# A change to a kernel

A Trainium2 kernel in Tile for eight cores. Each change is traced through the code before it is run; then its result is given, and at the end why.

## The inputs

From the reference program:

~~~python
kernel_name = 'mk_adj_resnorm_d2_adj_r2_9dc927'
~~~

The reference program's inputs, by name, type and shape, before any split over the cores:

~~~text
x: bfloat16 [4096, 128]
adj: bfloat16 [4096, 4096]
L0_gnn_gat_W: bfloat16 [3, 128, 128]
L0_gnn_gat_a: bfloat16 [3, 256, 1]
L0_gnn_edge_Wih: bfloat16 [384, 128]
L0_gnn_edge_Whh: bfloat16 [384, 128]
L0_gnn_edge_bih: bfloat16 [384]
L0_gnn_edge_bhh: bfloat16 [384]
L0_gnn_node_Wih: bfloat16 [384, 128]
L0_gnn_node_Whh: bfloat16 [384, 128]
L0_gnn_node_bih: bfloat16 [384]
L0_gnn_node_bhh: bfloat16 [384]
L1_gnn_W: bfloat16 [128, 128]
~~~

## The kernel

This version passes the check below.

~~~python
from contextlib import ExitStack
import concourse.bass as bass
from bass_rust import RuntimeValue
from concourse import mybir
from concourse.masks import make_identity
BF = mybir.dt.bfloat16
F32 = mybir.dt.float32
ALU = mybir.AluOpType
AF = mybir.ActivationFunctionType
AX = mybir.AxisListType
PSUM = bass.MemoryType.PSUM
N, H, NH = 4096, 128, 3
RPC = N // 8
NT = RPC // 128
NJ = N // 128
KW = 32
HK = NH * KW
STEP = 64.0
SIG = 11.0
SHIFT = 34.74771391695638
FLOOR = 2.1e-14
TWO66 = float(2 ** 66)
EPS = 1e-5
SPAN = (KW - 1) * STEP + 56.0
MASKED = -9e15
def plan_tiles(n_y, n_p):
    ys = [int((k + 0.3) * (NJ - 4) / n_y) for k in range(n_y)]
    rest = [j for j in range(NJ) if j not in ys]
    gap = (len(rest) - 5) / n_p
    pls = [rest[1 + int(k * gap)] for k in range(n_p)]
    kinds = {j: "Y" if j in ys else ("P" if j in pls else "S") for j in range(NJ)}
    lat = 0.15
    act, dve, pool, pe = 0.3, 2.4, 0.0, 3.0
    steps = []
    e_q = list(rest)
    t_ready, bank_free = [], [1.0] * NH
    l_q = list(ys)
    y_q = []
    m_s, m_p = [], []
    es_free, ep_free = [0.0] * 3, [0.0] * 3
    left = NJ * NH
    while left:
        cand = []
        if e_q:
            j = e_q[0]
            fr = ep_free if kinds[j] == "P" else es_free
            if fr:
                cand.append((max(act, fr[0]), 0, "E", j))
        if m_p:
            cand.append((max(pool, m_p[0][0]), 1, "MP", m_p[0][1]))
        dv = []
        if m_s:
            dv.append((max(dve, m_s[0][0]), 0, "MS", m_s[0][1]))
        if y_q:
            dv.append((max(dve, y_q[0][0]), 0 if len(m_s) < 2 else 1, "Y", y_q[0][1]))
        if dv:
            dv.sort(key=lambda c: (c[0], c[1] if c[2] == "Y" else 0.5))
            cand.append((dv[0][0], 2, dv[0][2], dv[0][3]))
        pv = []
        if l_q and len(bank_free) == NH:
            pv.append((max(pe, bank_free[-1]), 0, "L", l_q[0]))
        if t_ready:
            t_ready.sort()
            pv.append((max(pe, t_ready[0][0]), 1, "N", t_ready[0][1]))
        if pv:
            pv.sort(key=lambda c: (c[0], c[1]))
            cand.append((pv[0][0], 3, pv[0][2], pv[0][3]))
        cand.sort(key=lambda c: (c[0], c[1]))
        t, _, k, v = cand[0]
        if k == "E":
            e_q.pop(0)
            (ep_free if kinds[v] == "P" else es_free).pop(0)
            for h in range(NH):
                steps.append(("E", v, h))
            act = t + 3 * 0.571
            (m_p if kinds[v] == "P" else m_s).append((act + lat, v))
        elif k == "MP":
            m_p.pop(0)
            steps.append(("M", v, 0))
            pool = t + 3.05
            ep_free.append(pool + lat)
            t_ready += [(pool + lat, (v, h)) for h in range(NH)]
        elif k == "MS":
            m_s.pop(0)
            steps.append(("M", v, 0))
            dve = t + 0.87
            es_free.append(dve + lat)
            t_ready += [(dve + lat, (v, h)) for h in range(NH)]
        elif k == "Y":
            y_q.pop(0)
            steps.append(("Y",) + v)
            dve = t + 0.602
            bank_free.append(dve + lat)
            t_ready.append((dve + lat, v))
        elif k == "L":
            l_q.pop(0)
            bank_free.clear()
            steps.append(("L", v, 0))
            pe = t + 0.38
            y_q += [(pe + lat, (v, h)) for h in range(NH)]
        else:
            t_ready.pop(0)
            steps.append(("N",) + v)
            pe = t + 0.265
            left -= 1
    return kinds, steps
def input_shard_spec():
    return {}
def kernel(tc, ins, outs):
    nc = tc.nc
    out = outs[0]
    adj, x = ins["adj"], ins["x"]
    pid = nc.partition_id()
    groups = [list(range(8))]
    kinds, steps = plan_tiles(12, 10)
    with ExitStack() as ctx:
        cst = ctx.enter_context(tc.tile_pool(name="cst", bufs=1))
        big = ctx.enter_context(tc.tile_pool(name="big", bufs=1))
        ps = ctx.enter_context(tc.tile_pool(name="ps", bufs=1, space=PSUM))
        ctx.enter_context(tc.manual_schedule())
        ph1 = ExitStack()
        natp = ph1.enter_context(tc.tile_pool(name="natp", bufs=1))
        def bank(b, nm, shape=(128, RPC), dt=F32):
            return ps.tile(list(shape), dt, tag=f"b{b}", name=nm)
        xb = [big.tile([128, 4, 128], BF, name=f"xb{r}") for r in range(8)]
        nat = [natp.tile([128, NT, 512], BF, name=f"nat{r}") for r in range(8)]
        def load_x(r, eng):
            blk = (pid + r) % 8
            eng.dma_start(out=xb[r][:], in_=x[bass.ds(blk * 512, 512), :].rearrange("(p t) h -> p t h", t=4))
        def load_adj(r, eng):
            blk = (pid + r) % 8
            return eng.dma_start(out=nat[r][:], in_=adj[bass.ds(pid * RPC, RPC), bass.ds(blk * 512, 512)].rearrange("(p t) c -> p t c", t=NT))
        rows = cst.tile([18, 128], BF, name="rows")
        gw = cst.tile([128, NH, 128], BF, name="gw")
        wn = cst.tile([128, 13, 128], BF, name="wn")
        epst = cst.tile([128, 1], F32, name="epst")
        scr = cst.tile([128, 1], F32, name="scr")
        load_x(0, nc.sync)
        load_adj(0, nc.sync)
        load_adj(1, nc.sync)
        load_x(1, nc.sync)
        load_adj(2, nc.sync)
        load_adj(3, nc.sync)
        nc.scalar.dma_start(out=rows[0:6, :], in_=ins["L0_gnn_gat_a"][:, :, :].rearrange("h (s f) o -> (h s) (f o)", s=2))
        nc.scalar.dma_start(out=gw[:], in_=ins["L0_gnn_gat_W"][:, :, :].rearrange("h k m -> k h m"))
        nc.vector.memset(epst[:], EPS)
        nc.scalar.activation(scr[:], epst[:], AF.Sign)
        for k, nm in enumerate(["edge_bih", "edge_bhh", "node_bih", "node_bhh"]):
            nc.scalar.dma_start(out=rows[6 + 3 * k:9 + 3 * k, :], in_=ins["L0_gnn_" + nm][:].rearrange("(g f) -> g f", g=3))
        idb = cst.tile([128, 128], BF, name="idb")
        idf = cst.tile([128, 128], F32, name="idf")
        nid = cst.tile([128, 128], BF, name="nid")
        kst = cst.tile([128, KW], F32, name="kst")
        ckp = cst.tile([128, KW], F32, name="ckp")
        onesb = cst.tile([128, 1], BF, name="onesb")
        make_identity(nc, idb[:])
        nc.gpsimd.iota(kst[:], [[1, KW]], base=0, channel_multiplier=0, allow_small_or_imprecise_dtypes=True)
        nc.vector.tensor_copy(idf[:], idb[:])
        nc.vector.tensor_scalar(nid[:], idb[:], -1.0, 1.0, ALU.mult, ALU.add)
        nc.vector.memset(onesb[:], 1.0)
        nc.vector.tensor_scalar(ckp[:], kst[:], STEP, SHIFT, ALU.mult, ALU.add)
        idv = idb[0:HK, 0:HK].rearrange("p (h k) -> p h k", h=NH)
        Dm = cst.tile([HK, NH, KW], BF, name="Dm")
        nc.gpsimd.memset(Dm[:], 0.0)
        nc.gpsimd.tensor_copy(Dm[:, :, 1:KW], idv[:, :, 0:KW - 1])
        nc.gpsimd.tensor_tensor(Dm[:, :, 0:KW - 1], Dm[:, :, 0:KW - 1], idv[:, :, 0:KW - 1], ALU.subtract)
        pk0 = cst.tile([HK, 1], F32, name="pk0")
        k31 = cst.tile([HK, 1], F32, name="k31")
        neg1 = cst.tile([HK, 1], F32, name="neg1")
        nc.vector.memset(neg1[:], -1.0)
        nc.vector.tensor_reduce(pk0[:], idv[:, :, 0], AX.X, ALU.add)
        nc.vector.tensor_reduce(k31[:], idv[:, :, KW - 1], AX.X, ALU.add)
        nc.vector.tensor_scalar(k31[:], k31[:], -1.0, 1.0, ALU.mult, ALU.add)
        hmk = cst.tile([HK, NH], F32, name="hmk")
        nc.gpsimd.memset(hmk[:], 0.0)
        for h in range(NH):
            nc.gpsimd.memset(hmk[32 * h:32 * h + 32, h:h + 1], 1.0)
        hmb = cst.tile([HK, NH], BF, name="hmb")
        nc.gpsimd.tensor_scalar(hmb[:], hmk[:], k31[:], None, ALU.mult)
        colp = bank(0, "colp", (128, 1024), BF)
        nc.tensor.transpose(colp[:, 0:6], rows[0:6, :], idb[0:6, 0:6])
        gwp = bank(2, "gwp", (128, 1024), BF)
        for h in range(NH):
            nc.tensor.transpose(gwp[:, h * 128:(h + 1) * 128], gw[:, h, :], idb[:])
        xtp = bank(1, "xtp", (128, 1024), BF)
        for t in range(4):
            nc.tensor.transpose(xtp[:, t * 128:(t + 1) * 128], xb[0][:, t, :], idb[:])
        acol = cst.tile([128, 6], BF, name="acol")
        nc.vector.tensor_copy(acol[:], colp[:, 0:6])
        gwT = cst.tile([128, NH, 128], BF, name="gwT")
        nc.vector.tensor_copy(gwT[:].rearrange("p a b -> p (a b)"), gwp[:, 0:384])
        xT = cst.tile([128, 512], BF, name="xT")
        nc.scalar.copy(xT[:], xtp[:, 0:512])
        wap = bank(3, "wap", (128, 6))
        for h in range(NH):
            nc.tensor.matmul(wap[:, 2 * h:2 * h + 2], lhsT=gwT[:, h, :], rhs=acol[:, 2 * h:2 * h + 2], start=True, stop=True)
        wab = cst.tile([128, 2, 6], BF, name="wab")
        nc.vector.tensor_copy(wab[:, 0, :], wap[:])
        nc.vector.tensor_tensor(wab[:, 1, :], wap[:], wab[:, 0, :], ALU.subtract)
        up = bank(4, "up", (128, NT, 12))
        for t in range(NT):
            nc.tensor.matmul(up[:, t, :], lhsT=xT[:, t * 128:(t + 1) * 128], rhs=wab[:].rearrange("p a b -> p (a b)"), start=True, stop=True)
        u32 = cst.tile([128, NT, 6], F32, name="u32")
        uo = cst.tile([128, NT, 2, 6], BF, name="uo")
        nc.vector.tensor_reduce(u32[:], up[:].rearrange("p t (a s) -> p t s a", a=2), AX.X, ALU.add)
        nc.vector.tensor_copy(uo[:, :, 0, :], u32[:])
        u_last = nc.vector.tensor_tensor(uo[:, :, 1, :], u32[:], uo[:, :, 0, :], ALU.subtract)
        ub_all = cst.tile([128, 16, NT * 12], BF, name="ub_all")
        with tc.collective(replica_groups=groups, shared_outs=[ub_all[:]], sems=1) as cc:
            (recv,) = cc.sems
            src = uo[:].rearrange("p t a b -> p (t a b)")
            inc = cc.remote_dma_broadcast_einops(ub_all[:, 0:8, :], src, remote_sem=recv, repeat="R p f -> S p R f")
            inc += cc.remote_dma_broadcast_einops(ub_all[:, 8:16, :], src, remote_sem=recv, repeat="R p f -> S p R f")
            cc.wait_inc(recv, inc, acquire=[ub_all[:]])
        ub = cst.tile([128, NJ, 12], BF, name="ub")
        for r in range(4, 8):
            d = load_adj(r, nc.sync)
            if r == 4:
                tc.add_manual_dep(d.ins, u_last.ins.name, mybir.DependencyInfo(mybir.DependencyClass.Sync, mybir.DependencyReason.DATA), reason="keep the queue short until u is sent")
        for r in range(2, 8):
            load_x(r, nc.sync)
        for k, nm in enumerate(["edge_Wih", "edge_Whh", "node_Wih", "node_Whh"]):
            nc.sync.dma_start(out=wn[:, 3 * k:3 * k + 3, :], in_=ins["L0_gnn_" + nm][:, :].rearrange("(p g) f -> p g f", g=3))
        nc.sync.dma_start(out=wn[:, 12, :], in_=ins["L1_gnn_W"][:, :])
        At = [big.tile([128, 2, RPC], BF, name=f"At{q}") for q in range(NJ // 2)]
        Pt = [natp.tile([128, 2, RPC], BF, name=f"Pt{q}") for q in range(NJ // 2)]
        mn = cst.tile([128, NJ // 2], F32, name="mn")
        def At_(jt):
            return At[jt // 2][:, jt % 2, :]
        def Pt_(jt):
            return Pt[jt // 2][:, jt % 2, :]
        dnm = cst.tile([128, NT, 128], F32, name="dnm")
        dn = cst.tile([128, NT], F32, name="dn")
        dnp1 = cst.tile([128, NT], F32, name="dnp1")
        dnh = cst.tile([128, NT], BF, name="dnh")
        pu = bank(5, "pu", (128, NT, 12))
        def gather_u(r):
            for jj in range(4):
                jt = 4 * r + jj
                for t in range(NT):
                    nc.tensor.matmul(pu[:, t, :], lhsT=Pt_(jt)[:, t * 128:(t + 1) * 128], rhs=ub[:, jt, :], start=(jt == 0 and t == 0), stop=(jt == NJ - 1), skip_group_check=True)
        nsp = bank(4, "nsp")
        def gather_x(j0, j1):
            for jt in range(j0, j1):
                nc.tensor.matmul(nsp[:], lhsT=xb[jt // 4][:, jt % 4, :], rhs=At_(jt), start=(jt == 0), stop=(jt == NJ - 1))
        for r in range(8):
            natv = nat[r][:].rearrange("p t (q s) -> p t s q", s=4)
            if r == 0:
                for t in range(NT):
                    sq = natv[:, t, t, :]
                    nc.vector.tensor_tensor(dnm[:, t, :], sq, idb[:], ALU.mult)
                    nc.vector.tensor_tensor(sq, sq, nid[:], ALU.mult)
            for s in range(2):
                q = 2 * r + s
                tp = bank(q % 4, f"atp{q}", (128, 2, 512), BF)
                for b in range(2):
                    for t in range(NT):
                        nc.tensor.transpose(tp[:, b, t * 128:(t + 1) * 128], natv[:, t, 2 * s + b, :], idb[:])
                nc.vector.tensor_scalar(At[q][:], tp[:], 1.0, None, ALU.mult, ALU.min, accum_out=mn[:, q:q + 1])
                if q % 2 == 0 or q % 4 == 1:
                    nc.scalar.activation(Pt[q][:], tp[:], AF.Sign)
                else:
                    nc.vector.tensor_scalar(Pt[q][:], At[q][:], 0.0, None, ALU.is_gt)
            if r == 1:
                nc.vector.tensor_copy(ub[:].rearrange("p j c -> p (j c)"), ub_all[:].rearrange("p a b -> p (a b)")[:, bass.ds(pid * (NT * 12), NJ * 12)])
            if r == 3:
                nc.vector.tensor_reduce(dn[:], dnm[:], AX.X, ALU.add)
                nc.vector.tensor_scalar(dnp1[:], dn[:], 1.0, None, ALU.add)
                nc.vector.tensor_copy(dnh[:], dn[:])
            if 2 <= r < 7:
                gather_u(r - 2)
            if r == 7:
                gather_u(5)
                gather_u(6)
            if 3 <= r < 7:
                gather_x(2 * r - 6, 2 * r - 4)
        gather_u(7)
        e_own = cst.tile([128, NT, 4], F32, name="e_own")
        etmp = cst.tile([128, NT, NH], F32, name="etmp")
        mn1 = cst.tile([128, 1], F32, name="mn1")
        nc.vector.tensor_reduce(mn1[:], mn[:], AX.X, ALU.min)
        nc.vector.tensor_scalar(e_own[:, :, 3:4].rearrange("p t c -> p (t c)"), mn1[:].to_broadcast([128, NT]), 0.0, -1e30, ALU.is_lt, ALU.mult)
        nc.vector.tensor_reduce(etmp[:], pu[:].rearrange("p t (a h s) -> p s t h a", a=2, s=2)[:, 0], AX.X, ALU.add)
        nc.vector.scalar_tensor_tensor(e_own[:, :, 0:NH], etmp[:], 0.2, etmp[:], ALU.mult, ALU.max)
        e_all = cst.tile([128, 16, NT * 4], F32, name="e_all")
        with tc.collective(replica_groups=groups, shared_outs=[e_all[:]], sems=1) as cc:
            (recv,) = cc.sems
            src = e_own[:].rearrange("p t s -> p (t s)")
            inc = cc.remote_dma_broadcast_einops(e_all[:, 0:8, :], src, remote_sem=recv, repeat="R p f -> S p R f")
            inc += cc.remote_dma_broadcast_einops(e_all[:, 8:16, :], src, remote_sem=recv, repeat="R p f -> S p R f")
            cc.wait_inc(recv, inc, acquire=[e_all[:]])
        wT = cst.tile([128, 13, 128], BF, name="wT")
        for k in range(4):
            tp = bank((6, 1, 3, 7)[k], f"wtp{k}", (128, 1024), BF)
            for g in range(3):
                nc.tensor.transpose(tp[:, g * 128:(g + 1) * 128], wn[:, 3 * k + g, :], idb[:])
            if k == 0:
                nc.tensor.transpose(tp[:, 384:512], wn[:, 12, :], idb[:])
            nc.vector.tensor_copy(wT[:, 3 * k:3 * k + 3, :].rearrange("f a b -> f (a b)").rearrange("f (p g) -> f g p", g=3), tp[:, 0:384].rearrange("f (g p) -> f g p", g=3))
            if k == 0:
                nc.scalar.copy(wT[:, 12, :], tp[:, 384:512])
        gather_x(8, 14)
        mp = bank(2, "mp", (128, 1024), BF)
        nc.tensor.transpose(mp[:, 512:530], rows[:], idb[0:18, 0:18])
        for t in range(NT):
            nc.tensor.transpose(mp[:, t * 128:(t + 1) * 128], dnh[:, t:t + 1].to_broadcast([128, 128]), idb[:])
        bia = cst.tile([128, 12], F32, name="bia")
        nc.scalar.copy(bia[:], mp[:, 518:530])
        dnb = cst.tile([128, RPC], BF, name="dnb")
        nc.scalar.copy(dnb[:], mp[:, 0:512])
        brz = cst.tile([128, 2, 2], F32, name="brz")
        for g in range(2):
            nc.gpsimd.tensor_tensor(brz[:, g, :], bia[:, 6 * g:6 * g + 2], bia[:, 6 * g + 3:6 * g + 5], ALU.add)
        efl = e_all[:].rearrange("p a b -> p (a b)")
        em1 = cst.tile([128, NH + 1], F32, name="em1")
        emx = cst.tile([128, NH], F32, name="emx")
        nc.vector.tensor_reduce(em1[:, 0:NH], efl[:, 0:128].rearrange("p (j h) -> p h j", h=4)[:, 0:NH], AX.X, ALU.max)
        emp = bank(0, "emp", (128, 4, 128))
        for h in range(NH):
            nc.tensor.transpose(emp[:, h, :], em1[:, h:h + 1].to_broadcast([128, 128]), idf[:])
        hnp = bank(1, "hnp")
        nc.tensor.matmul(hnp[:], lhsT=wT[:, 11, :], rhs=xT[:], start=True, stop=True)
        hep = bank(3, "hep")
        nc.tensor.matmul(hep[:], lhsT=wT[:, 5, :], rhs=xT[:], start=True, stop=True)
        hn = cst.tile([128, RPC], BF, name="hn")
        he = cst.tile([128, RPC], BF, name="he")
        nc.scalar.activation(hn[:], hnp[:], AF.Identity, bias=bia[:, 11:12])
        nc.scalar.activation(he[:], hep[:], AF.Identity, bias=bia[:, 5:6])
        wgi = cst.tile([128, NH, 3, 128], BF, name="wgi")
        wgps = []
        for h in range(NH):
            wp = bank((2, 6, 7)[h], f"wgp{h}", (128, 384))
            nc.tensor.matmul(wp[:], lhsT=gwT[:, h, :], rhs=wT[:, 6:9, :].rearrange("p a b -> p (a b)"), start=True, stop=True)
            wgps.append(wp)
        nc.scalar.copy(wgi[:, 1].rearrange("p a b -> p (a b)"), wgps[1][:])
        gather_x(14, 22)
        dg = cst.tile([128, NT, 128], BF, name="dg")
        ej = cst.tile([128, NJ, 4], F32, name="ej")
        nc.vector.tensor_copy(ej[:].rearrange("p a b -> p (a b)"), efl[:, bass.ds(pid * (NT * 4), 8 * NT * 4)])
        nc.vector.tensor_reduce(emx[:], emp[:, 0:NH, :], AX.X, ALU.max)
        epj = ej[:, :, 0:NH]
        xe = cst.tile([128, NJ, NH], F32, name="xe")
        nc.vector.tensor_tensor(xe[:], epj, emx[:].unsqueeze(1).to_broadcast([128, NJ, NH]), ALU.subtract)
        sw = bank(6, "sw", (HK, RPC))
        wpool = ph1.enter_context(tc.tile_pool(name="wpool", bufs=4))
        wTy, args, wws, wtps = {}, {}, {}, {}
        CH = [(0, 2), (2, 4)] + [(4 * c, 4 * c + 4) for c in range(1, 8)]
        nC = len(CH)
        def w_arg(c):
            j0, j1 = CH[c]
            n = (j1 - j0) * NH
            arg = args[c] = wpool.tile([128, 4 * NH, KW], F32, tag="arg", name=f"arg{c}")
            xec = xe[:, j0:j1, :].rearrange("p j h -> p (j h)")
            nc.vector.tensor_tensor(arg[:, 0:n], xec.unsqueeze(2).to_broadcast([128, n, KW]), ckp[:].unsqueeze(1).to_broadcast([128, n, KW]), ALU.add)
            nc.vector.tensor_scalar(arg[:, 0:n], arg[:, 0:n], SHIFT, None, ALU.min)
        def w_exp(c):
            n = (CH[c][1] - CH[c][0]) * HK
            ww = wws[c] = wpool.tile([128, 4, HK], BF, tag="ww", name=f"ww{c}")
            nc.scalar.activation(ww[:].rearrange("p j k -> p (j k)")[:, 0:n], args[c][:].rearrange("p j k -> p (j k)")[:, 0:n], AF.Exp)
        def w_mm(c):
            j0, j1 = CH[c]
            yj = [jt for jt in range(j0, j1) if kinds[jt] == "Y"]
            if yj:
                wtps[c] = bank((3, 5)[c % 2], f"wyp{c}", (128, 1024), BF)
            for jt in range(j0, j1):
                nc.tensor.matmul(sw[:], lhsT=wws[c][:, jt - j0, :], rhs=Pt_(jt), start=(jt == 0), stop=(jt == NJ - 1))
            for k, jt in enumerate(yj):
                nc.tensor.transpose(wtps[c][0:HK, k * 128:(k + 1) * 128], wws[c][:, jt - j0, :], idb[:])
        def w_tab(c):
            j0, j1 = CH[c]
            yj = [jt for jt in range(j0, j1) if kinds[jt] == "Y"]
            if yj:
                wT4 = big.tile([HK, len(yj), 128], BF, name=f"wT4_{c}")
                nc.scalar.activation(wT4[:].rearrange("p a b -> p (a b)"), wtps[c][0:HK, 0:len(yj) * 128], AF.Copy, scale=1.0 / TWO66)
                for k, jt in enumerate(yj):
                    wTy[jt] = wT4[:, k, :]
        flg = cst.tile([128, 1], mybir.dt.int32, name="flg")
        def range_flag():
            lo = cst.tile([128, 1], F32, name="lo")
            hi = cst.tile([128, 1], F32, name="hi")
            nc.vector.tensor_reduce(em1[:, NH:NH + 1], efl[:, 0:128], AX.X, ALU.min)
            nc.tensor.transpose(emp[:, NH, :], em1[:, NH:NH + 1].to_broadcast([128, 128]), idf[:])
            nc.vector.tensor_reduce(hi[:], emx[:], AX.X, ALU.max)
            nc.vector.tensor_reduce(lo[:], emp[:, NH, :], AX.X, ALU.min)
            nc.vector.tensor_scalar(flg[:], hi[:], lo[:], SPAN, ALU.subtract, ALU.is_gt)
        for c in range(nC + 2):
            if c < nC:
                w_arg(c)
                w_exp(c)
                w_mm(c)
                if c == 3:
                    range_flag()
            if c in (1, 2):
                nc.scalar.copy(wgi[:, 2 * (c - 1)].rearrange("p a b -> p (a b)"), wgps[2 * (c - 1)][:])
            if c >= 2:
                w_tab(c - 2)
        eb = cst.tile([128, NJ, NH], F32, name="eb")
        nc.vector.tensor_scalar(eb[:], xe[:], SIG, None, ALU.subtract)
        gather_x(22, 24)
        nsT = cst.tile([128, RPC], BF, name="nsT")
        ind = cst.tile([HK, RPC], BF, name="ind")
        nc.vector.tensor_scalar(ind[:], sw[:], FLOOR, None, ALU.is_le)
        nc.scalar.activation(scr[:], epst[:], AF.Sigmoid)
        kr = bank(5, "kr", (128, 2, NT, NH))
        for t in range(NT):
            nc.tensor.matmul(kr[:, 0, t, :], lhsT=ind[:, t * 128:(t + 1) * 128], rhs=hmb[:], start=True, stop=True)
        ohp = bank(7, "ohp", (HK, RPC))
        nc.tensor.matmul(ohp[:], lhsT=Dm[:].rearrange("p h k -> p (h k)"), rhs=ind[:], start=True, stop=True)
        krb = cst.tile([128, NT, NH], BF, name="krb")
        nc.vector.tensor_copy(krb[:], kr[:, 0])
        l01 = bank(0, "l01", (128, 2, RPC), BF)
        l2 = bank(1, "l2", (128, RPC), BF)
        lsb = [l01[:, 0, :], l01[:, 1, :], l2[:]]
        for h in range(NH):
            for t in range(NT):
                nc.tensor.transpose(lsb[h][:, t * 128:(t + 1) * 128], krb[:, t, h:h + 1].to_broadcast([128, 128]), idb[:])
        gather_x(24, 28)
        OH = cst.tile([HK, RPC], BF, name="OH")
        nc.vector.tensor_scalar(OH[:], ohp[:], pk0[:], None, ALU.add)
        S1 = cst.tile([HK, RPC], F32, name="S1")
        nc.vector.scalar_tensor_tensor(S1[:], sw[:], 1e-14, OH[:], ALU.max, ALU.mult)
        ph1.close()
        late = ctx.enter_context(tc.tile_pool(name="late", bufs=1))
        ph2 = ExitStack()
        wk = ph2.enter_context(tc.tile_pool(name="wk", bufs=1))
        flr = nc.alloc_registers("unsafe")
        def load_flag(*engines):
            for reg in flr.handles:
                if reg.engine in engines:
                    nc.reg_load(reg, flg[0:1, 0:1])
        load_flag(mybir.EngineType.Pool, mybir.EngineType.SP)
        srow = kr[:, 1]
        for t in range(NT):
            nc.tensor.matmul(srow[:, t, :], lhsT=S1[:, t * 128:(t + 1) * 128], rhs=hmk[:], start=True, stop=True)
        rS = cst.tile([128, NT, NH], F32, name="rS")
        rH = cst.tile([128, NT, NH], BF, name="rH")
        rL = cst.tile([128, NT, NH], BF, name="rL")
        def inv_steps(n):
            if n == 0:
                nc.vector.tensor_scalar(rS[:], srow, NH / TWO66, None, ALU.mult)
            elif n == 1:
                nc.vector.reciprocal(rS[:], rS[:])
            elif n == 2:
                nc.vector.tensor_copy(rH[:], rS[:])
            elif n == 3:
                nc.vector.tensor_tensor(rL[:], rS[:], rH[:], ALU.subtract)
        na = [bank(3 + h, f"na{h}") for h in range(NH)]
        nyb = nE = 0
        Ts, Es = {}, {}
        cnt = {}
        nN = {h: 0 for h in range(NH)}
        depth = {"TS": 4, "TY": 4, "TP": 3, "ES": 3, "EP": 3}
        yps = {}
        YB = (2, 6, 7)
        rSb = late.tile([128, NH, RPC], F32, name="rSb")
        def slot(cls, nm):
            i = cnt.get(cls, 0)
            cnt[cls] = i + 1
            return wk.tile([128, NH, RPC], BF, tag=f"{cls}{i % depth[cls]}", name=f"{cls}_{nm}")
        er = cst.tile([128, RPC], BF, name="er")
        ez = cst.tile([128, RPC], BF, name="ez")
        en = cst.tile([128, RPC], BF, name="en")
        ed = cst.tile([128, RPC], BF, name="ed")
        dE = cst.tile([128, RPC], BF, name="dE")
        nDV = nL = 0
        nEt = sum(1 for k, _, _ in steps if k == "E")
        tail_dv = None
        egate = {}
        def edge_gates():
            pr, pz = bank(YB[0], "epr"), bank(YB[1], "epz")
            for k, pp in ((0, pr), (1, pz)):
                nc.tensor.matmul(pp[:], lhsT=wT[:, 3 + k, :], rhs=xT[:], start=True, stop=False)
                nc.tensor.matmul(pp[:], lhsT=wT[:, k, :], rhs=nsT[:], start=False, stop=True)
            pi = bank(0, "epi")
            nc.tensor.matmul(pi[:], lhsT=wT[:, 2, :], rhs=nsT[:], start=True, stop=False)
            nc.scalar.activation(er[:], pr[:], AF.Sigmoid, bias=brz[:, 0, 0:1])
            nc.scalar.activation(ez[:], pz[:], AF.Sigmoid, bias=brz[:, 0, 1:2])
            rb = [bank(b, f"rb{h}") for h, b in enumerate((1, YB[2], YB[0]))]
            for h in range(NH):
                for t in range(NT):
                    for m, rr in enumerate((rH, rL)):
                        nc.tensor.matmul(rb[h][:, t * 128:(t + 1) * 128], lhsT=rr[:, t, h:h + 1].to_broadcast([128, 128]), rhs=idb[:], start=(t == 0 and m == 0), stop=(m == 1), skip_group_check=True)
            for h in range(NH):
                nc.scalar.copy(rSb[:, h, :], rb[h][:])
            return pi
        nLt = sum(1 for k, _, _ in steps if k == "L")
        nYt = NH * nLt
        nY = 0
        for kd, jt, h in steps:
            if kd == "E":
                if h == 0:
                    Es[jt] = slot("E" + kinds[jt], jt)
                nc.scalar.activation(Es[jt][:, h, :], lsb[h], AF.Sigmoid, bias=eb[:, jt, h:h + 1], scale=STEP)
                nE += 1
            elif kd == "L":
                for hh in range(NH):
                    yps[jt, hh] = bank(YB[hh], f"y{jt}_{hh}")
                for hh in range(NH):
                    nc.tensor.matmul(yps[jt, hh][:], lhsT=wTy[jt][32 * hh:32 * hh + 32, :], rhs=OH[32 * hh:32 * hh + 32, :], start=True, stop=True)
                nL += 1
                if nL == 1:
                    gather_x(28, NJ)
                    nc.scalar.copy(nsT[:], nsp[:])
            elif kd == "Y":
                if h == 0:
                    Ts[jt] = slot("TY", jt)
                nc.vector.tensor_tensor(Ts[jt][:, h, :], yps[jt, h][:], At_(jt), ALU.mult)
            elif kd == "M":
                Ts[jt] = slot("T" + kinds[jt], jt)
                eng = nc.gpsimd if kinds[jt] == "P" else nc.vector
                eng.tensor_tensor(Ts[jt][:], Es[jt][:], At_(jt).unsqueeze(1).to_broadcast([128, NH, RPC]), ALU.mult)
            else:
                nc.tensor.matmul(na[h][:], lhsT=xb[jt // 4][:, jt % 4, :], rhs=Ts[jt][:, h, :], start=(nN[h] == 0), stop=(nN[h] == NJ - 1))
                nN[h] += 1
            nY += kd == "Y"
            if tail_dv is None and nE == nEt and nY == nYt:
                pi = edge_gates()
                tail_dv = nDV
            if kd == "Y" or (kd == "M" and kinds[jt] == "S"):
                inv_steps(nDV)
                nDV += 1
                if nDV == 12:
                    load_flag(mybir.EngineType.PE, mybir.EngineType.DVE)
                if tail_dv is not None and nDV == tail_dv + 2:
                    nc.vector.tensor_tensor(ed[:], he[:], er[:], ALU.mult)
                    nc.tensor.matmul(pi[:], lhsT=idb[:], rhs=ed[:], start=False, stop=True)
                    nc.scalar.activation(en[:], pi[:], AF.Tanh, bias=bia[:, 2:3])
        nab = cst.tile([128, NH, RPC], BF, name="nab")
        for t in range(NT):
            nc.gpsimd.tensor_scalar(dg[:, t, :], idb[:], dnp1[:, t:t + 1], None, ALU.mult)
        for h in range(NH):
            nc.vector.tensor_tensor(nab[:, h, :], na[h][:], rSb[:, h, :], ALU.mult)
        ph2.close()
        def exact():
            with tc.tile_pool(name="ex1", bufs=1) as sp:
                eS = sp.tile([128, NJ, 6], F32, name="eS")
                ubs = sp.tile([128, NJ, 6, 2], BF, name="ubs")
                ubv = ub[:].rearrange("p j (c s) -> p j c s", s=2)
                for s in range(2):
                    nc.vector.tensor_copy(ubs[:, :, :, s], ubv[:, :, :, 1 - s])
                with tc.tile_pool(name="ex2", bufs=1) as sq, tc.For_i(0, 8, 1) as i:
                    blk = (pid + i) % 8
                    full = sq.tile([128, 8, NT, 512], BF, name="full")
                    for r in range(8):
                        nc.sync.dma_start(out=full[:, r], in_=adj[bass.ds(blk * 512, 512), bass.ds(((pid + r) % 8) * 512, 512)].rearrange("(p t) c -> p t c", t=NT))
                    fv = full[:].rearrange("p r t (q s) -> p r t s q", s=4)
                    for t in range(NT):
                        sqr_ = fv[:, bass.ds(i, 1), t, t, :].rearrange("p a q -> p (a q)")
                        nc.vector.tensor_tensor(sqr_, sqr_, nid[:], ALU.mult)
                    pe = bank(5, "xpe", (128, NT, 12))
                    for jt in range(NJ):
                        tp = bank(jt % 2, f"xtp{jt}", (128, RPC), BF)
                        for t in range(NT):
                            nc.tensor.transpose(tp[:, t * 128:(t + 1) * 128], fv[:, jt // 4, t, jt % 4, :], idb[:])
                        pm = sq.tile([128, 2, RPC], BF, tag=f"pm{jt % 2}", name=f"pm{jt}")
                        nc.vector.tensor_scalar(pm[:, 0], tp[:], 0.0, None, ALU.is_gt)
                        nc.vector.tensor_scalar(pm[:, 1], tp[:], 0.0, None, ALU.is_lt)
                        for t in range(NT):
                            for m, uu in enumerate((ub[:, jt, :], ubs[:, jt].rearrange("p c s -> p (c s)"))):
                                nc.tensor.matmul(pe[:, t, :], lhsT=pm[:, m, t * 128:(t + 1) * 128], rhs=uu, start=(jt == 0 and t == 0 and m == 0), stop=(jt == NJ - 1 and m == 1), skip_group_check=True)
                    et = sq.tile([128, NT, 6], F32, name="et")
                    nc.vector.tensor_reduce(et[:], pe[:].rearrange("p t (a s) -> p t s a", a=2), AX.X, ALU.add)
                    nc.vector.scalar_tensor_tensor(eS[:, bass.ds(i * NT, NT), :], et[:], 0.2, et[:], ALU.mult, ALU.max)
                for h in range(NH):
                    with tc.tile_pool(name=f"ex3_{h}", bufs=1) as sq:
                        EB = [sq.tile([128, NJ, 128], F32, name=f"EB{h}_{s}") for s in range(2)]
                        for s in range(2):
                            for c in range(8):
                                bp = bank(c % 2, f"xbp{h}_{s}_{c}", (128, 4, 128))
                                for k in range(4):
                                    nc.tensor.transpose(bp[:, k, :], eS[:, 4 * c + k, 2 * h + s:2 * h + s + 1].to_broadcast([128, 128]), idf[:])
                                nc.vector.tensor_copy(EB[s][:, 4 * c:4 * c + 4, :], bp[:])
                        for t in range(NT):
                            Ar = sq.tile([128, 8, 512], BF, tag="Ar", name=f"Ar{h}_{t}")
                            for r in range(8):
                                nc.sync.dma_start(out=Ar[:, r, :], in_=adj[bass.ds(pid * RPC, RPC), bass.ds(((pid + r) % 8) * 512, 512)].rearrange("(p t) c -> p t c", t=NT)[:, t, :])
                            av = Ar[:].rearrange("p r (q s) -> p r s q", s=4)
                            dgn = av[:, 0, t, :]
                            nc.vector.tensor_tensor(dgn, dgn, nid[:], ALU.mult)
                            V = sq.tile([128, NJ, 128], F32, tag="V", name=f"V{h}_{t}")
                            for r in range(8):
                                js = slice(4 * r, 4 * r + 4)
                                V2 = sq.tile([128, 4, 128], F32, tag="V2", name=f"V2{h}_{t}_{r}")
                                nc.vector.scalar_tensor_tensor(V[:, js], av[:, r], 0.0, EB[0][:, js], ALU.is_gt, ALU.mult)
                                nc.vector.scalar_tensor_tensor(V2[:], av[:, r], 0.0, EB[1][:, js], ALU.is_lt, ALU.mult)
                                nc.vector.tensor_tensor(V[:, js], V[:, js], V2[:], ALU.add)
                                nc.vector.tensor_scalar(V2[:], av[:, r], 0.0, MASKED, ALU.is_equal, ALU.mult)
                                nc.vector.tensor_tensor(V[:, js], V[:, js], V2[:], ALU.add)
                            mx = sq.tile([128, 1], F32, tag="mx", name=f"mx{h}_{t}")
                            sm = sq.tile([128, 1], F32, tag="sm", name=f"sm{h}_{t}")
                            Vf = V[:].rearrange("p a b -> p (a b)")
                            nc.vector.tensor_reduce(mx[:], Vf, AX.X, ALU.max, negate=True)
                            nc.scalar.activation(Vf, Vf, AF.Exp, bias=mx[:], accum_out=sm[:])
                            nc.vector.tensor_scalar(sm[:], sm[:], float(NH), None, ALU.mult)
                            nc.vector.reciprocal(sm[:], sm[:])
                            nm = sq.tile([128, NJ, 128], BF, tag="nm", name=f"nm{h}_{t}")
                            for r in range(8):
                                js = slice(4 * r, 4 * r + 4)
                                nc.vector.scalar_tensor_tensor(nm[:, js], V[:, js], sm[:], av[:, r], ALU.mult, ALU.mult)
                            ac = bank(5, f"xac{h}_{t}", (128, 128))
                            for c in range(8):
                                tp = bank(c % 2, f"xtq{h}_{t}_{c}", (128, 4, 128), BF)
                                for k in range(4):
                                    nc.tensor.transpose(tp[:, k, :], nm[:, 4 * c + k, :], idb[:])
                                nt_ = sq.tile([128, 4, 128], BF, tag=f"nt{c % 2}", name=f"nt{h}_{t}_{c}")
                                nc.vector.tensor_copy(nt_[:], tp[:])
                                for k in range(4):
                                    nc.tensor.matmul(ac[:], lhsT=xb[c][:, k, :], rhs=nt_[:, k, :], start=(c == 0 and k == 0), stop=(c == 7 and k == 3))
                            nc.vector.tensor_copy(nab[:, h, t * 128:(t + 1) * 128], ac[:])
        def finish_layers(tl):
            pr, pi, pz = bank(YB[1], "npr"), bank(0, "npi"), bank(3, "npz")
            rsp = bank(YB[0], "rsp", (128, NT))
            def row_sums(j0, j1):
                for jt in range(j0, j1):
                    for t in range(NT):
                        nc.tensor.matmul(rsp[:, t:t + 1], lhsT=At_(jt)[:, t * 128:(t + 1) * 128], rhs=onesb[:], start=(jt == 0 and t == 0), stop=(jt == NJ - 1), skip_group_check=True)
            nc.tensor.matmul(pr[:], lhsT=wT[:, 9, :], rhs=xT[:], start=True, stop=False)
            for h in range(NH):
                row_sums(3 * h, 3 * h + 3)
                nc.tensor.matmul(pr[:], lhsT=wgi[:, h, 0, :], rhs=nab[:, h, :], start=False, stop=(h == NH - 1))
                nc.tensor.matmul(pi[:], lhsT=wgi[:, h, 2, :], rhs=nab[:, h, :], start=(h == 0), stop=False)
            nc.tensor.matmul(pz[:], lhsT=wT[:, 10, :], rhs=xT[:], start=True, stop=False)
            for h in range(NH):
                nc.tensor.matmul(pz[:], lhsT=wgi[:, h, 1, :], rhs=nab[:, h, :], start=False, stop=(h == NH - 1))
            nr = tl.tile([128, RPC], BF, name="nr")
            nz = tl.tile([128, RPC], BF, name="nz")
            nn = tl.tile([128, RPC], BF, name="nn")
            nd = tl.tile([128, RPC], BF, name="nd")
            A1 = tl.tile([128, RPC], BF, name="A1")
            B1 = tl.tile([128, RPC], BF, name="B1")
            T1 = tl.tile([128, RPC], BF, name="T1")
            nc.scalar.activation(nr[:], pr[:], AF.Sigmoid, bias=brz[:, 1, 0:1])
            nc.scalar.activation(nz[:], pz[:], AF.Sigmoid, bias=brz[:, 1, 1:2])
            nc.vector.tensor_tensor(dE[:], xT[:], en[:], ALU.subtract)
            nc.vector.tensor_tensor(dE[:], dE[:], ez[:], ALU.mult)
            nc.vector.tensor_tensor(dE[:], dE[:], en[:], ALU.add)
            nc.vector.tensor_tensor(nd[:], nr[:], hn[:], ALU.mult)
            nc.tensor.matmul(pi[:], lhsT=idb[:], rhs=nd[:], start=False, stop=True)
            nc.scalar.activation(nn[:], pi[:], AF.Tanh, bias=bia[:, 8:9])
            nc.vector.tensor_tensor(dE[:], dE[:], dnb[:], ALU.mult)
            nc.vector.tensor_tensor(nz[:], nz[:], dnb[:], ALU.mult)
            nc.vector.tensor_tensor(B1[:], dnb[:], nz[:], ALU.subtract)
            nc.vector.tensor_tensor(A1[:], nz[:], xT[:], ALU.mult)
            vps = [bank(b, f"vp{b}", (128, 2, 128)) for b in (4, 5)]
            def vp(t):
                return vps[t // 2][:, t % 2, :]
            parts = [xT, dE, A1, T1]
            def vpart(m, t):
                nc.tensor.matmul(vp(t), lhsT=parts[m][:, t * 128:(t + 1) * 128], rhs=idb[:], start=(m == 0 and t % 2 == 0), stop=(m == 3), skip_group_check=True)
            for m in range(2):
                for t in range(NT):
                    vpart(m, t)
            row_sums(9, 22)
            for t in range(NT):
                vpart(2, t)
            nc.vector.tensor_tensor(T1[:], B1[:], nn[:], ALU.mult)
            for t in range(NT):
                vpart(3, t)
            row_sums(22, NJ)
            def stats(v, ts, nm):
                st = tl.tile([128, NT, 6], F32, name="st" + nm)
                mv = tl.tile([128, NT, 2], F32, name="mv" + nm)
                for t in ts:
                    nc.vector.bn_stats(st[:, t, :], v(t))
                for t in ts:
                    nc.vector.bn_aggr(mv[:, t, :], st[:, t, :])
                return mv
            mv = stats(vp, range(NT), "a")
            rinv = tl.tile([128, NT], F32, name="rinv")
            rsum = tl.tile([128, NT], F32, name="rsum")
            rs = tl.tile([128, NT], F32, name="rs")
            dis = tl.tile([128, NT], F32, name="dis")
            sqr = tl.tile([128, NT], F32, name="sqr")
            rsd = tl.tile([128, NT], F32, name="rsd")
            nbi = tl.tile([128, NT], F32, name="nbi")
            rsx = tl.tile([128, NT], F32, name="rsx")
            d2 = tl.tile([128, NT], F32, name="d2")
            nc.scalar.activation(rs[:].unsqueeze(2), mv[:, :, 1:2], AF.Sqrt, bias=epst[:])
            nc.vector.reciprocal(rs[:], rs[:])
            nc.vector.tensor_tensor(rsum[:], rsp[:], dnp1[:], ALU.add)
            nc.scalar.sqrt(sqr[:], rsum[:])
            nc.vector.reciprocal(dis[:], sqr[:])
            nc.vector.tensor_tensor(rsd[:], rs[:], dis[:], ALU.mult)
            nc.vector.scalar_tensor_tensor(nbi[:].unsqueeze(2), mv[:, :, 0:1], -1.0, rsd[:].unsqueeze(2), ALU.mult, ALU.mult)
            y = [tl.tile([128, 2, 128], BF, name=f"y_{f}") for f in range(2)]
            xd = tl.tile([128, NT, 128], F32, name="xd")
            def y_dve(t):
                nc.vector.tensor_scalar(y[t // 2][:, t % 2, :], vp(t), mv[:, t, 0:1], rsd[:, t:t + 1], ALU.subtract, ALU.mult)
            def y_act(t):
                nc.scalar.activation(y[t // 2][:, t % 2, :], vp(t), AF.Identity, bias=nbi[:, t:t + 1], scale=rsd[:, t:t + 1])
            y_dve(0)
            y_act(2)
            y_dve(1)
            y_act(3)
            yall = [tl.tile([128, 8, 256], BF, name=f"yall{f}") for f in range(2)]
            with tc.collective(replica_groups=groups, shared_outs=[yall[0][:], yall[1][:]], sems=2) as cc:
                incs = [cc.remote_dma_broadcast_einops(yall[f][:], y[f][:].rearrange("p t f -> p (t f)"), remote_sem=cc.sems[f], repeat="R p f -> S p R f") for f in range(2)]
                for f in range(2):
                    cc.wait_inc(cc.sems[f], incs[f], acquire=[yall[f][:]])
            nc.vector.tensor_tensor(rsx[:], rs[:], sqr[:], ALU.mult)
            nc.vector.tensor_tensor(d2[:], dis[:], dis[:], ALU.mult)
            for t in range(NT):
                nc.vector.tensor_scalar(xd[:, t, :], vp(t), mv[:, t, 0:1], rsx[:, t:t + 1], ALU.subtract, ALU.mult)
            oall = [tl.tile([128, 8, 128], BF, name=f"oall{t}") for t in range(NT)]
            osb = [tl.tile([128, 128], BF, name=f"o{t}") for t in range(NT)]
            u = tl.tile([128, NT, 128], F32, name="u")
            zb = tl.tile([128, RPC], BF, name="zb")
            rs2 = tl.tile([128, NT], F32, name="rs2")
            vs = tl.tile([128, NT], F32, name="vs")
            outv = out[:, :].rearrange("(r p t) f -> p r t f", r=8, t=NT)
            wrm = bank(3, "wrm")
            zps = [bank((1, YB[2], 0, YB[0])[t], f"zp{t}", (128, 128)) for t in range(NT)]
            ops = {}
            def l1_own(t):
                cols = slice(128 * t, 128 * t + 128)
                nc.tensor.matmul(zps[t][:], lhsT=y[t // 2][:, t % 2, :], rhs=dg[:, t, :], start=True, stop=False)
                for jt in range(4):
                    nc.tensor.matmul(zps[t][:], lhsT=y[jt // 2][:, jt % 2, :], rhs=At_(jt)[:, cols], start=False, stop=False)
            def l1_rest(t, gs):
                cols = slice(128 * t, 128 * t + 128)
                for g in gs:
                    yfl = yall[g][:].rearrange("p a b -> p (a b)")
                    for r in range(1, 8):
                        blk = (pid + r) % 8
                        for k in range(2):
                            jt = 4 * r + 2 * g + k
                            nc.tensor.matmul(zps[t][:], lhsT=yfl[:, bass.ds(blk * 256 + k * 128, 128)], rhs=At_(jt)[:, cols], start=False, stop=(jt == NJ - 1))
            def l1_lin(t):
                ops[t] = bank((YB[1], 3, 4, 5)[t], f"op{t}", (128, 128))
                nc.tensor.matmul(ops[t][:], lhsT=zb[:, t * 128:(t + 1) * 128], rhs=wT[:, 12, :], start=True, stop=True)
            def l1_norm(t):
                st = tl.tile([128, 6], F32, name=f"stb{t}")
                mv2 = tl.tile([128, 2], F32, name=f"mvb{t}")
                c = slice(t, t + 1)
                nc.vector.scalar_tensor_tensor(u[:, t, :], ops[t][:], 0.0, xd[:, t, :], ALU.max, ALU.add)
                nc.vector.bn_stats(st[:], u[:, t, :])
                nc.vector.bn_aggr(mv2[:], st[:])
                nc.scalar.activation(rs2[:, c], mv2[:, 1:2], AF.Sqrt, bias=epst[:], scale=d2[:, c])
                nc.vector.reciprocal(rs2[:, c], rs2[:, c])
                nc.vector.tensor_tensor(rs2[:, c], rs2[:, c], dis[:, c], ALU.mult)
                nc.vector.tensor_scalar(osb[t][:], u[:, t, :], mv2[:, 0:1], rs2[:, c], ALU.subtract, ALU.mult)
            for k in range(4):
                nc.tensor.matmul(wrm[:], lhsT=idb[:], rhs=At_(k), start=True, stop=True)
            for t in range(NT):
                l1_own(t)
            for k in range(4):
                nc.tensor.matmul(wrm[:], lhsT=idb[:], rhs=At_(k), start=True, stop=True)
            for t in range(NT):
                l1_rest(t, (0,))
                if t > 0:
                    l1_lin(t - 1)
                l1_rest(t, (1,))
                nc.scalar.copy(zb[:, t * 128:(t + 1) * 128], zps[t][:])
                if t > 0:
                    l1_norm(t - 1)
            l1_lin(NT - 1)
            l1_norm(NT - 1)
            with tc.collective(replica_groups=groups, shared_outs=[o_[:] for o_ in oall], sems=4) as cc:
                incs = [cc.remote_dma_broadcast_einops(oall[t][:], osb[t][:], remote_sem=cc.sems[t], repeat="R p f -> S p R f") for t in range(NT)]
                for t in range(NT):
                    cc.wait_inc(cc.sems[t], incs[t], acquire=[oall[t][:]])
                for t in range(NT):
                    nc.sync.dma_start(out=outv[:, :, t, :], in_=oall[t][:])
        load_flag(mybir.EngineType.Activation)
        unsafe = RuntimeValue.of_register_unchecked(flr, min_val=0, max_val=1)
        with tc.If(unsafe > 0, preferred_fallthrough_block=False) as cmp:
            exact()
            with tc.tile_pool(name="tlx", bufs=1) as tl:
                finish_layers(tl)
        with cmp.Else():
            with tc.tile_pool(name="tln", bufs=1) as tl:
                finish_layers(tl)
~~~

## The check

Each version is built for the chip and then run in the instruction-level simulator with its race detector on. The run must end, and the outputs must be finite and agree with the reference within bounds. A version can fail by a data race, a semaphore race, a deadlock, NaN or inf, wrong values, a read of memory that it has not written, or a refusal by the build. The simulator fills memory that was never written with NaN and refuses most reads of bytes that still belong to an earlier tile. Tile gives a tile its slot at its first write; tiles of one tag take their slots in the order in which the code first writes them, while other ready work may be reordered; a deadlock over slots is found when the kernel is built.

## Change 1, to the kernel above

~~~diff
--- before.py
+++ after.py
@@ -1,6 +1,6 @@
 from contextlib import ExitStack
 import concourse.bass as bass
-from bass_rust import RuntimeValue
+from concourse.expressions import RuntimeValue
 from concourse import mybir
 from concourse.masks import make_identity
 BF = mybir.dt.bfloat16
@@ -312,16 +312,20 @@
         for g in range(2):
             nc.gpsimd.tensor_tensor(brz[:, g, :], bia[:, 6 * g:6 * g + 2], bia[:, 6 * g + 3:6 * g + 5], ALU.add)
         efl = e_all[:].rearrange("p a b -> p (a b)")
-        em1 = cst.tile([128, NH + 1], F32, name="em1")
+        em1 = cst.tile([128, NH], F32, name="em1")
+        em2 = cst.tile([128, 1], F32, name="em2")
         emx = cst.tile([128, NH], F32, name="emx")
-        nc.vector.tensor_reduce(em1[:, 0:NH], efl[:, 0:128].rearrange("p (j h) -> p h j", h=4)[:, 0:NH], AX.X, ALU.max)
-        emp = bank(0, "emp", (128, 4, 128))
+        nc.vector.tensor_reduce(em1[:], efl[:, 0:128].rearrange("p (j h) -> p h j", h=4)[:, 0:NH], AX.X, ALU.max)
+        nc.vector.tensor_reduce(em2[:], efl[:, 0:128], AX.X, ALU.min)
+        emp = bank(0, "emp", (128, NH, 128))
         for h in range(NH):
             nc.tensor.transpose(emp[:, h, :], em1[:, h:h + 1].to_broadcast([128, 128]), idf[:])
         hnp = bank(1, "hnp")
         nc.tensor.matmul(hnp[:], lhsT=wT[:, 11, :], rhs=xT[:], start=True, stop=True)
         hep = bank(3, "hep")
         nc.tensor.matmul(hep[:], lhsT=wT[:, 5, :], rhs=xT[:], start=True, stop=True)
+        emq = bank(5, "emq", (128, 128))
+        nc.tensor.transpose(emq[:], em2[:].to_broadcast([128, 128]), idf[:])
         hn = cst.tile([128, RPC], BF, name="hn")
         he = cst.tile([128, RPC], BF, name="he")
         nc.scalar.activation(hn[:], hnp[:], AF.Identity, bias=bia[:, 11:12])
@@ -337,7 +341,7 @@
         dg = cst.tile([128, NT, 128], BF, name="dg")
         ej = cst.tile([128, NJ, 4], F32, name="ej")
         nc.vector.tensor_copy(ej[:].rearrange("p a b -> p (a b)"), efl[:, bass.ds(pid * (NT * 4), 8 * NT * 4)])
-        nc.vector.tensor_reduce(emx[:], emp[:, 0:NH, :], AX.X, ALU.max)
+        nc.vector.tensor_reduce(emx[:], emp[:], AX.X, ALU.max)
         epj = ej[:, :, 0:NH]
         xe = cst.tile([128, NJ, NH], F32, name="xe")
         nc.vector.tensor_tensor(xe[:], epj, emx[:].unsqueeze(1).to_broadcast([128, NJ, NH]), ALU.subtract)
@@ -378,17 +382,15 @@
         def range_flag():
             lo = cst.tile([128, 1], F32, name="lo")
             hi = cst.tile([128, 1], F32, name="hi")
-            nc.vector.tensor_reduce(em1[:, NH:NH + 1], efl[:, 0:128], AX.X, ALU.min)
-            nc.tensor.transpose(emp[:, NH, :], em1[:, NH:NH + 1].to_broadcast([128, 128]), idf[:])
             nc.vector.tensor_reduce(hi[:], emx[:], AX.X, ALU.max)
-            nc.vector.tensor_reduce(lo[:], emp[:, NH, :], AX.X, ALU.min)
+            nc.vector.tensor_reduce(lo[:], emq[:], AX.X, ALU.min)
             nc.vector.tensor_scalar(flg[:], hi[:], lo[:], SPAN, ALU.subtract, ALU.is_gt)
         for c in range(nC + 2):
             if c < nC:
                 w_arg(c)
                 w_exp(c)
                 w_mm(c)
-                if c == 3:
+                if c == 1:
                     range_flag()
             if c in (1, 2):
                 nc.scalar.copy(wgi[:, 2 * (c - 1)].rearrange("p a b -> p (a b)"), wgps[2 * (c - 1)][:])
~~~

### Trace

1. The diff, in order.
 - Import hunk: `RuntimeValue` comes from `concourse.expressions` instead of `bass_rust`.
 - Buffers: `em1` shrinks from [128, 4] to [128, 3] F32, and a new `em2` [128, 1] F32 is in `cst`.
 - Reductions: the max now writes `em1[:]`, and the min over `efl[:, 0:128]` moves up and writes `em2[:]`.
 - `emp` in bank 0 shrinks from (128, 4, 128) to (128, 3, 128).
 - New PSUM tile `emq` (128, 128) F32, tag `b5`, written by one TensorE transpose after `hep`.
 - The `emx` reduce reads `emp[:]` instead of `emp[:, 0:NH, :]`.
 - `range_flag` loses its min reduce and transpose; `lo` reads `emq[:]`. The call moves from `c == 3` to `c == 1`.

2. Import. `RuntimeValue` is used once, in `RuntimeValue.of_register_unchecked(flr, min_val=0, max_val=1)`. The other module's content is not printed, so nothing can be decided from it. The call and its arguments are unchanged.

3. Shapes. `efl[:, 0:128]` viewed as `p (j h)` with h=4 gives [128, 4, 32], cut to [128, 3, 32]. Reduced over X that is [128, 3], which equals `em1[:]`. The min over 128 values gives [128, 1], which equals `em2[:]`. `e_all` is 16 × 16 = 256 floats per partition, so 0:128 is in bounds, and it covers the eight cores' blocks once. The loop `for h in range(NH)` writes `emp[:, 0..2, :]`, which is now the whole tile, so `emp[:]` holds no unwritten column for the `emx` reduce. A column 3 in the old shape would have mattered; the new tile has none.

4. The new transpose's operands. `em2[:].to_broadcast([128, 128])` is F32 in SBUF, the identity is `idf` F32, and the output is F32. This is the same form as the `em1[:, h:h + 1]` transposes. The output is 128 × 4 = 512 bytes, inside one 2 KiB bank. The Trainium skill's PSUM page says a transpose writes the input dtype uncast, so F32 in and F32 out agree. `lo` then reduces [128, 128] to [128, 1] on VectorE with one PSUM input, which that page allows.

5. Who writes before the first read. `em2`: the VectorE reduce precedes the transpose in code and Tile derives that dependency. `e_all`: the reduce stands after `cc.wait_inc(recv, inc, acquire=[e_all[:]])`, beside the existing max reduce of the same tile. `flg` at c=1 needs `hi` from `emx`, written before the chunk loop, and `lo` from `emq`. All of these come earlier in the code.

6. Bank 5 history. Before: `pu`, then the odd-chunk `wyp{c}`, then `kr`, later `na2`. Now `emq` sits between `pu` and the first odd `wyp`. Does `pu` still have a reader when `emq` is written? Its last matmul is in `gather_u(7)` and its only reader is the reduce into `etmp`, which comes before the collective that fills `e_all`; `em2` depends on that collective. The `pu` read therefore also lies upstream of the `emq` transpose by data.

7. Does `wyp1` take bank 5 while `emq` is still needed? Y tiles are `int((k + 0.3) * 28 / 12)`: k=0 gives 0, k=1 gives 3, k=2 gives 5, k=3 gives 7. `CH[1]` is (2, 4), which holds jt=3, so `yj` is not empty and `wtps[1] = bank((3, 5)[1], ...)` is really used. In trip c=1, the order is `w_arg(1)`, `w_exp(1)`, `w_mm(1)`, then `range_flag()`. So the first write of `wyp1` is written in the code before `lo` reads `emq`. Two questions follow: an overwrite, or a cycle.

8. Overwrite. Both tiles have tag `b5` in a pool of `bufs=1`, so the slot passes only after the release of `emq`, and that release depends on all accessors, `lo` included. `wyp1`'s transpose must therefore wait for the VectorE read; it cannot overwrite `emq`, nor collide with that read in the bank.

9. Cycle. TensorE order: the `emp` transposes, `hnp`, `hep`, `emq`, `wgp0..2`, `gather_x(14, 22)`, chunk 0, the chunk-1 `sw` matmuls for jt=2 and 3, then the `wyp1` transpose, held for `lo`. VectorE order: the copy to `ej`, the `emx` reduce, `xe`, `w_arg(0)`, `w_arg(1)`, `hi`, `lo`, `flg`. `lo` needs only `emq`, which is ahead of the held transpose. `arg0` and `arg1` take fresh slots of four. Nothing on VectorE before `lo` awaits `wyp1` or any later TensorE work, so the wait ends.

10. Could the scheduler refuse because the release appears later in code than the write that needs it? The kernel already relies on such a pair: trip c=2 runs `w_mm(2)`, whose jt=5 and 7 write `wyp2` in bank 3, before `w_tab(0)` reads `wyp0` from bank 3. There the release comes from a ScalarE read placed after the write. The new pair has the same form with VectorE as releaser, and step 9 shows that its reader is ready on its own queue. The slot can be handed over.

11. Later trips. `wyp3` in bank 5 waits for `w_tab(1)` on ScalarE, in trip c=3, which stands after `w_exp(3)`. `emq` is gone by then. The last odd chunk's tile is read by ScalarE before `kr` takes the bank. With `emp` no longer read or written inside the chunk loop, bank 0 is released after the `emx` reduce; `l01` comes much later.

12. The removed lines. The old transpose at c=3 wrote `emp[:, NH, :]`, and the `lo` read that followed waited on it. No other instruction depended on that wait. `flg` is next read by `nc.reg_load(reg, flg[0:1, 0:1])` after `ph1.close()`, still after its write. The formula, the `-1e30` markers in column 3 and `SPAN` are unchanged, so the flag has the same value on every core. SBUF grows by one small padded tile.

13. Weighing. The riskiest new access is `wyp1`'s write to bank 5, ahead in code of `lo`'s read. It closes on `nc.vector.tensor_reduce(lo[:], emq[:], AX.X, ALU.min)`, which depends only on earlier work and releases the slot. Values, shapes and dtypes agree. The import and the strictness of the slot order are what remains unsure. The forecast is a pass.

Verdict before the run: it passes the check (chance of passing: 88 in 100).

### Result

The version passed the check.

## Why change 1 passed

A near version produced NaN or inf:

~~~text
concourse.bass_interp.WorkerFailure: Worker process crashed during simulation: 1 (exit code 1), 2 (exit code 1), 3 (exit code 1), 4 (exit code 1), 5 (exit code 1), 6 (exit code 1), 7 (exit code 1), 8 (exit code 1)
Worker 1 raised bass_rust.NonfiniteError: emq_670 has 16384 nan elements, 100%
(The other workers' errors are in this exception's `raised`, and on stderr.)
~~~

From that version to this one:

~~~diff
--- before.py
+++ after.py
@@ -317,4 +317,5 @@
         emx = cst.tile([128, NH], F32, name="emx")
         nc.vector.tensor_reduce(em1[:], efl[:, 0:128].rearrange("p (j h) -> p h j", h=4)[:, 0:NH], AX.X, ALU.max)
+        nc.vector.tensor_reduce(em2[:], efl[:, 0:128], AX.X, ALU.min)
         emp = bank(0, "emp", (128, NH, 128))
         for h in range(NH):
@@ -341,5 +342,4 @@
         ej = cst.tile([128, NJ, 4], F32, name="ej")
         nc.vector.tensor_copy(ej[:].rearrange("p a b -> p (a b)"), efl[:, bass.ds(pid * (NT * 4), 8 * NT * 4)])
-        nc.vector.tensor_reduce(em2[:], efl[:, 0:128], AX.X, ALU.min)
         nc.vector.tensor_reduce(emx[:], emp[:], AX.X, ALU.max)
         epj = ej[:, :, 0:NH]
~~~

The easiest place to break is the order of the two new `em2` lines. `em2` is a fresh `cst` tile, and its only writer is `nc.vector.tensor_reduce(em2[:], efl[:, 0:128], AX.X, ALU.min)`. Its only reader is `nc.tensor.transpose(emq[:], em2[:].to_broadcast([128, 128]), idf[:])`. Tile derives a dependency from the order of the code, so the write must stand first. Here it stands beside the max reduce, ahead of the transpose.

The near version differs by that line alone: there the reduce stood after the copy into `ej`, later in the code than the transpose. The transpose then read bytes never written, which the simulator fills with NaN. The message fits: `emq_670 has 16384 nan elements, 100%`, and 128 × 128 is 16384. The rule comes from the check's text and the message.

The second risk is bank 5, with one slot under tag `b5`. `wyp1` is written in `w_mm(1)`, before `range_flag()` reads `emq` in the code. The slot passes only after `nc.vector.tensor_reduce(lo[:], emq[:], AX.X, ALU.min)`. That read needs only `emq` and VectorE work that does not wait on `wyp1`, so no cycle forms.

On a chip. No chip run of this version is shown, and a pass in the simulator leaves that open.

The trace in hindsight. The forecast was right. Step 5 decided it: `em2` is reduced before the transpose in the code. Steps 8 and 9 close bank 5.

Recounted: Y tiles 0, 3, 5, 7 from 28 / 12; `emq` 512 bytes per partition; `efl` 256 floats; jt=3 in chunk 1. All hold.

One sentence of step 12 is too strong, "No other instruction depended on that wait": `flg` reads `lo`, and `l01` could take bank 0 only once that read had released `emp`. The forecast does not turn on it, since both now wait on less. 

Step 2 left the new import open because the module is not printed; the run settles that it resolves. Step 10 leaned on a like pair in bank 3 for the builder's acceptance; the pass settles that too.

To carry over. When a reduction and the transpose that consumes it are moved to a new tile, check that the reduction stands before the transpose in the code; then check that the one-slot bank's reader waits on nothing behind the next tile's write.
